# A change to a kernel

A Trainium2 kernel in Tile for eight cores. Each change is traced through the code before it is run; then its result is given, and at the end why.

## The inputs

From the reference program:

~~~python
kernel_name = 'mk_flamingo_gated_d1_seqx_r2_88a314'
~~~

The reference program's inputs, by name, type and shape, before any split over the cores:

~~~text
x: bfloat16 [4, 2048, 512]
ctx_1024: bfloat16 [4, 128, 512]
g_xattn: bfloat16 [1]
g_ffn: bfloat16 [1]
L0_xattn_Wq: bfloat16 [512, 512]
L0_xattn_bq: bfloat16 [512]
L0_xattn_Wk: bfloat16 [512, 512]
L0_xattn_bk: bfloat16 [512]
L0_xattn_Wv: bfloat16 [512, 512]
L0_xattn_bv: bfloat16 [512]
L0_ffn_Wr: bfloat16 [512, 8]
L0_ffn_br: bfloat16 [8]
L0_ffn_W1: bfloat16 [8, 512, 2048]
L0_ffn_b1: bfloat16 [8, 2048]
L0_ffn_W2: bfloat16 [8, 2048, 512]
L0_ffn_b2: bfloat16 [8, 512]
~~~

## The kernel

This version passes the check below.

~~~python
import contextlib
import itertools
import concourse.bass as bass
from concourse import mybir
from concourse.libnrt import (
    PhysicalAddress,
    get_dma_mask_from_physical,
    logical_to_physical_core_id,
)
BF = mybir.dt.bfloat16
F32 = mybir.dt.float32
U32 = mybir.dt.uint32
AF = mybir.ActivationFunctionType
ALU = mybir.AluOpType
AX = mybir.AxisListType
ET = mybir.EngineType
P = 128
D = 512
KT = D // P
F = 2048
FT = F // P
T = 8
CTX = 128
E = 8
EPS = 1e-5
PRE = 256
SOLO = 7
ORDER = """
st1_1 n1T_pe0 st1_0 n1T_ev0:1 ctxT_pe fill:1 n1T_pe1 ag1_1 ctxT_ev kps ag1_0 n1T_ev1:1 pw1_0 fill:2
wqT_pe1 wqT_ev1:1 k0t_ev wqT_pe0 wqT_ev0 wqT_pe2 st1_3 wqT_pe3 sbp st1_2 ag1_2 ag1_3 wqT_ev2 wqT_ev3
oI2 st1_4 n1T_pe2 sb1 ag1_4 aps n1T_ev2 B0:1 pw1_1 a_ev st1_5 n1T_pe4 n1T_ev4 n1T_pe3 n1T_ev3 acs
ag1_5 tg n1T_pe6 B3:1 n1T_ev6 st1_7 n1T_pe5 B2:1 ac pw1_2 brh n1T_ev5 wr S0 B1 S1 n1T_pe7 st1_6 M0
ag1_7 b1p ag1_6 tgx B4 B5 pw1_3 M1 b1e S2 M2 E0 vps n1T_ev7:1 E1 oI5 B6 R1 PT1 R0 S3 E2 vsb:1 oI3
pTe1 B7 R2 M3 oV3 PT2 pTe2:1 oV2 PT0 oV5 cp3 oI1 pTe0 st2_2 oV1 st2_3 cp5 E3 ag2_2 oI4 st2_5 ag2_3
oV4 cp2 fill:2 oI0 st2_4 pw2_1 cp4 R3 ag2_5 cp1 oV0 ag2_4 fill:1 PT3 oI7 oI6 st2_0 pTe3 cp0 pw2_2
st2_1 oV7 oV6 ag2_0 cp7 n2_2:1 ag2_1 st2_6 n2_4:1 st2_7 pw2_0 ag2_6 cp6 ag2_7 n2_0 pw2_3 n2_1 n2_5:1
n2_3 fill:9 G1 G2 n2T_pe2 n2_6:1 n2T_pe3 G0 n2_7 G5 G7 n2T_ev2:1 G3 G4 G6 gsum lps n2T_pe1 n2T_pe0
n2T_ev1 n2T_ev0 mine n2T_ev3 n2T_pe4 touch lg mx ix n2T_ev4 n2T_pe5 n2T_ev5:1
""".split()
def input_shard_spec():
    return {
        "x": (("core_a", "core_b"), "hbm", None),
        "ctx_1024": (("core_a", "core_b"), None, None),
    }
def rank0_of(arm):
    rank = arm.logical % 8
    dst = logical_to_physical_core_id(arm.logical - rank, arm.node_id_4 & 1, trn_type="TRN2")
    pa = PhysicalAddress.from_phys(dst, node_id=arm.node_id_4)
    mask = get_dma_mask_from_physical(arm.pa.phys, dst)
    return rank, pa, mask
def kernel(tc, ins, outs):
    nc = tc.nc
    x_in = ins["x"][0, :, :].rearrange("(t p) d -> t p d", p=P)
    out_v = outs[0][:, :, :].rearrange("b (h t p) d -> t p (b h) d", h=2, p=P)
    W1 = ins["L0_ffn_W1"]
    W2 = ins["L0_ffn_W2"]
    groups = [list(range(8))]
    with (
        tc.sbuf_pool(name="w", bufs=1) as wp,
        tc.sbuf_pool(name="st", bufs=4) as sp,
        tc.psum_pool(name="ps", bufs=1) as pp,
        contextlib.ExitStack() as es,
    ):
        att = contextlib.ExitStack()
        ap = att.enter_context(tc.sbuf_pool(name="att", bufs=1))
        ctx_sb = ap.tile([P, D], BF, name="ctx_sb")
        wk = ap.tile([P, KT, D], BF, name="wk")
        wq = ap.tile([P, KT, D], BF, name="wq")
        wv = ap.tile([P, KT, D], BF, name="wv")
        xs = [ap.tile([P, 2, D], BF, name=f"x{t}") for t in range(4)]
        w1 = [wp.tile([P, KT, 512], BF, name=f"w1_{c}") for c in range(4)]
        w2 = [wp.tile([P, 4, D], BF, name=f"w2_{c}") for c in range(4)]
        w1p = wp.tile([P, E, KT, PRE], BF, name="w1p")
        pieces = [(t, 0, D) for t in range(T - 3)] + [(t, h * D // 2, (h + 1) * D // 2) for t in (T - 3, T - 2, T - 1) for h in range(2)]
        near, far = [], []
        for j, (t, lo, hi) in enumerate(pieces):
            near.append(wp.tile([P, 3, hi - lo], BF, name=f"near{j}"))
            far.append(wp.tile([P, 4, hi - lo], BF, name=f"far{j}"))
        peer = wp.tile([1, E], F32, name="peer")
        ident = wp.tile([P, P], BF, name="ident")
        warm = ap.tile([P, 512], BF, name="warm")
        ones = wp.tile([P, 1], BF, name="ones")
        sel = wp.tile([P, P], BF, name="sel")
        mhalf = wp.tile([P, 2], F32, name="mhalf")
        dummy = wp.tile([P, 1], F32, name="dummy")
        bq_sb = wp.tile([P, KT], BF, name="bq_sb")
        g_bc = wp.tile([P, 2], BF, name="g_bc")
        bv_row = ap.tile([1, D], BF, name="bv_row")
        b1_raw = ap.tile([P, P], BF, name="b1_raw")
        wr_bf = ap.tile([P, KT, E], BF, name="wr_bf")
        br_bf = wp.tile([1, E], BF, name="br_bf")
        tg = wp.tile([P, 2], F32, name="tg")
        tgx = wp.tile([P, 1], F32, name="tgx")
        wr = wp.tile([P, KT, E], F32, name="wr")
        brh = wp.tile([1, E], F32, name="brh")
        ctxT = ap.tile([P, KT, CTX], BF, name="ctxT")
        k0t = ap.tile([P, KT, CTX], BF, name="k0t")
        wqT = [ap.tile([P, KT, P], BF, name=f"wqT{k}") for k in range(KT)]
        a_sb = ap.tile([P, KT, CTX], BF, name="a_sb")
        sb = ap.tile([P, CTX], F32, name="sb")
        ac_sb = ap.tile([P, KT, CTX], BF, name="ac_sb")
        sd = [ap.tile([P, 2], F32, name=f"sd{g}") for g in range(4)]
        bt = [ap.tile([P, CTX], F32, name=f"bt{t}") for t in range(T)]
        sc = [ap.tile([P, 2, CTX], F32, name=f"sc{g}") for g in range(4)]
        v_sb = ap.tile([P, D], BF, name="v_sb")
        b1T = wp.tile([P, E, FT], F32, name="b1T")
        n1T = [ap.tile([P, KT, P], BF, name=f"n1T{t}") for t in range(T)]
        n2T = [wp.tile([P, KT, 512], BF, name=f"n2T{c}") for c in range(2)]
        x1 = [wp.tile([P, D], F32, name=f"x1_{t}") for t in range(T)]
        nrm = [ap.tile([P, D], BF, name=f"nrm{t}") for t in range(T)]
        bn = [ap.tile([P, 6], F32, name=f"bn{t}") for t in range(2 * T)]
        mv = [ap.tile([P, 2, 2], F32, name=f"mv{g}") for g in range(8)]
        ve = [ap.tile([P, 2], F32, name=f"ve{g}") for g in range(8)]
        rs = [ap.tile([P, 2], F32, name=f"rs{g}") for g in range(8)]
        nb = [ap.tile([P, 1], F32, name=f"nb{t}") for t in range(T)]
        nm = [ap.tile([P, 2], F32, name=f"nm{g}") for g in range(4)]
        sm = [ap.tile([P, 2], F32, name=f"sm{g}") for g in range(4)]
        rsm = [ap.tile([P, 2], F32, name=f"rsm{g}") for g in range(4)]
        pr = [ap.tile([P, 2, CTX], BF, name=f"pr{g}") for g in range(4)]
        pT = [ap.tile([P, 2, P], BF, name=f"pT{g}") for g in range(4)]
        gsum = wp.tile([P, KT], F32, name="gsum")
        mine = wp.tile([1, E], F32, name="mine")
        man = contextlib.ExitStack()
        man.enter_context(tc.manual_schedule())
        nc.gpsimd.memset(ident[:], 0.0)
        nc.gpsimd.affine_select(
            out=ident[:], in_=ident[:], compare_op=ALU.not_equal, fill=1.0, base=0, pattern=[[-1, P]], channel_multiplier=1
        )
        cc = es.enter_context(
            tc.collective(replica_groups=groups, sems=2 * len(pieces) - SOLO + 1, shared_outs=[peer[:]] + [l[:] for l in near + far])
        )
        def xsl(t):
            return xs[t // 2][:, t % 2]
        def ld_x(j):
            nc.sync.dma_start(xs[j][:], x_in[2 * j : 2 * j + 2].rearrange("t p d -> p t d"))
        ld_x(0)
        nc.sync.dma_start(ctx_sb[:], ins["ctx_1024"][0])
        nc.sync.dma_start(wk[:], ins["L0_xattn_Wk"].rearrange("(k p) h -> p k h", p=P))
        nc.sync.dma_start(wq[:], ins["L0_xattn_Wq"].rearrange("(k p) h -> p k h", p=P))
        ld_x(1)
        nc.sync.dma_start(bq_sb[:], ins["L0_xattn_bq"].rearrange("(k p) -> p k", p=P), allow_slow_non_contiguous=True)
        ld_x(2)
        nc.sync.dma_start(wv[:], ins["L0_xattn_Wv"].rearrange("(k p) h -> p k h", p=P))
        ld_x(3)
        nc.sync.dma_start(g_bc[:, 0:1], ins["g_xattn"].rearrange("(o d) -> o d", o=1).broadcast_to([P, 1]))
        nc.sync.dma_start(g_bc[:, 1:2], ins["g_ffn"].rearrange("(o d) -> o d", o=1).broadcast_to([P, 1]))
        nc.sync.dma_start(bv_row[:], ins["L0_xattn_bv"].rearrange("(o d) -> o d", o=1))
        nc.sync.dma_start(b1_raw[:], ins["L0_ffn_b1"].rearrange("e (t f) -> (e t) f", f=P))
        nc.sync.dma_start(wr_bf[:], ins["L0_ffn_Wr"].rearrange("(k p) e -> p k e", p=P))
        nc.sync.dma_start(br_bf[:], ins["L0_ffn_br"].rearrange("(o e) -> o e", o=1))
        for e in range(E):
            nc.sync.dma_start(w1p[:, e], W1[e, :, 0:PRE].rearrange("(k p) f -> p k f", p=P))
        nc.vector.memset(warm[:], 0.0)
        nc.vector.memset(ones[:], 1.0)
        nc.vector.memset(sel[:], 1.0)
        nc.gpsimd.memset(mhalf[:], -0.5)
        nc.scalar.activation(dummy[:], ones[:], AF.Exp)
        ps = {}
        def fill(n, tag="g", bufs=1):
            w = pp.tile([P, 512], F32, name="wps", tag=tag, bufs=bufs)
            for i in range(n):
                nc.tensor.matmul(w[:], warm[:, 0:P], warm[:], start=True, stop=True)
        def touch():
            w = pp.tile([P, 512], F32, name="wps", tag="mm", bufs=3)
            for e in range(E):
                nc.tensor.matmul(w[:, 0:64], w1p[:, e, 0, 0:P], warm[:, 0:64], start=True, stop=True)
        def tpose(key, src):
            tp = pp.tile([P, KT, P], BF, name="tp", tag="tp", bufs=2)
            for k in range(len(src)):
                nc.tensor.transpose(tp[:, k], src[k], ident[:])
            ps[key] = tp
        def bank(key, tag, shape):
            ps[key] = pp.tile(shape, F32, name=key, tag=tag, bufs=3 if tag == "mm" else 2)
            return ps[key]
        def cols(ap_):
            return [ap_[:, k * P : (k + 1) * P] for k in range(KT)]
        def copy(act, out, in_):
            if act:
                nc.scalar.copy(out, in_)
            else:
                nc.vector.tensor_copy(out, in_)
        def power(j):
            nc.gpsimd.tensor_scalar(ve[j][:], mv[j][:, :, 1], EPS, None, ALU.add)
            nc.gpsimd.tensor_tensor(rs[j][:], ve[j][:], mhalf[:], ALU.pow)
        def norm(j, t, src):
            i = t % 2
            nc.vector.tensor_scalar(nrm[t][:], src, mv[j][:, i, 0:1], rs[j][:, i : i + 1], ALU.subtract, ALU.mult)
        def step(op, alt):
            if op == "ctxT_pe":
                tpose("ctxT", cols(ctx_sb))
            elif op == "ctxT_ev":
                copy(not alt, ctxT[:], ps["ctxT"][:])
            elif op == "kps":
                kps = bank(op, "mm", [P, KT, CTX])
                for h in range(KT):
                    for k in range(KT):
                        nc.tensor.matmul(
                            kps[:, h], wk[:, k, h * P : (h + 1) * P], ctxT[:, k], start=(k == 0), stop=(k == KT - 1)
                        )
            elif op == "k0t_ev":
                copy(not alt, k0t[:], ps["kps"][:])
            elif op == "sbp":
                sbp = bank(op, "s", [P, CTX])
                for h in range(KT):
                    nc.tensor.matmul(
                        sbp[:],
                        bq_sb[:, h : h + 1].broadcast_to([P, P]),
                        k0t[:, h],
                        start=(h == 0),
                        stop=(h == KT - 1),
                    )
            elif op == "sb1":
                nc.vector.tensor_scalar(sb[:], ps["sbp"][:], -1.0, None, ALU.mult)
            elif op == "acs":
                acs = bank(op, "s", [P, CTX])
                for k in range(KT):
                    nc.tensor.matmul(acs[:], sel[:], a_sb[:, k], start=(k == 0), stop=(k == KT - 1))
            elif op == "ac":
                nc.vector.scalar_tensor_tensor(
                    ac_sb[:],
                    ps["acs"][:].unsqueeze(1).broadcast_to([P, KT, CTX]),
                    1.0 / D,
                    a_sb[:],
                    ALU.mult,
                    ALU.subtract,
                )
            elif op == "aps":
                aps = bank(op, "mm", [P, KT, CTX])
                for k in range(KT):
                    for h in range(KT):
                        nc.tensor.matmul(aps[:, k], wqT[k][:, h], k0t[:, h], start=(h == 0), stop=(h == KT - 1))
            elif op == "a_ev":
                copy(not alt, a_sb[:], ps["aps"][:])
            elif op == "vps":
                vps = bank(op, "mm", [P, D])
                for k in range(KT):
                    nc.tensor.matmul(vps[:], ctxT[:, k], wv[:, k], start=(k == 0), stop=False)
                nc.tensor.matmul(vps[:], sel[0:1, :], bv_row[:], start=False, stop=True)
            elif op == "tg":
                nc.scalar.activation(tg[:], g_bc[:], AF.Tanh)
            elif op == "tgx":
                nc.gpsimd.tensor_scalar(tgx[:], tg[:, 0:1], float(1.0 / D**0.5), None, ALU.mult)
            elif op == "vsb":
                if alt:
                    nc.scalar.activation(v_sb[:], ps["vps"][:], AF.Identity, scale=tgx[:])
                else:
                    nc.vector.tensor_scalar(v_sb[:], ps["vps"][:], tgx[:], None, ALU.mult)
            elif op == "b1p":
                tpose(op, [b1_raw[:]])
            elif op == "b1e":
                nc.vector.tensor_copy(b1T[:].rearrange("p e t -> p (e t)"), ps["b1p"][:, 0])
            elif op == "wr":
                nc.vector.tensor_copy(wr[:], wr_bf[:])
            elif op == "brh":
                nc.vector.tensor_scalar(brh[:], br_bf[:], 0.5, None, ALU.mult)
            elif op == "gsum":
                nc.vector.tensor_copy(gsum[:], ps["gps"][:, 0:KT])
            elif op == "lps":
                lps = pp.tile([P, 16], F32, name="lps", tag="g", bufs=1)
                for k in range(KT):
                    nc.tensor.matmul(lps[0:1, 0:E], gsum[:, k : k + 1], wr[:, k], start=(k == 0), stop=(k == KT - 1))
                ps[op] = lps
            elif op == "mine":
                nc.vector.scalar_tensor_tensor(
                    mine[:], ps["lps"][0:1, 0:E], 1.0 / 2048, brh[:], ALU.mult, ALU.add
                )
            else:
                kind, t = op.rstrip("0123456789").rstrip("_"), int(op[-1])
                pair(kind, t, alt)
        def pair(kind, t, alt):
            g, i = t // 2, t % 2
            if kind == "wqT_pe":
                tpose(f"wqT{t}", cols(wq[:, t]))
            elif kind == "wqT_ev":
                copy(not alt, wqT[t][:], ps[f"wqT{t}"][:])
            elif kind == "st1":
                nc.vector.bn_stats(bn[t][:], xsl(t))
            elif kind == "ag1":
                nc.vector.bn_aggr(mv[g][:, i], bn[t][:])
            elif kind == "pw1":
                power(t)
                nc.gpsimd.tensor_tensor(sd[t][:], ve[t][:], rs[t][:], ALU.mult)
            elif kind == "B":
                if alt:
                    nc.scalar.activation(bt[t][:], sb[:], AF.Copy, scale=sd[g][:, i : i + 1])
                else:
                    nc.gpsimd.tensor_scalar(bt[t][:], sb[:], sd[g][:, i : i + 1], None, ALU.mult)
            elif kind == "n1T_pe":
                tpose(f"n1T{t}", cols(xsl(t)))
            elif kind == "n1T_ev":
                copy(not alt, n1T[t][:], ps[f"n1T{t}"][:])
            elif kind == "S":
                s = bank(f"s{t}", "s", [P, 2, CTX])
                for j in range(2):
                    for k in range(KT):
                        nc.tensor.matmul(s[:, j], n1T[2 * t + j][:, k], ac_sb[:, k], start=(k == 0), stop=(k == KT - 1))
            elif kind == "M":
                for j in range(2):
                    nc.vector.tensor_tensor_reduce(
                        out=sc[t][:, j],
                        in0=ps[f"s{t}"][:, j],
                        in1=bt[2 * t + j][:],
                        scale=rs[t][:, j : j + 1],
                        scalar=3.0e38,
                        op0=ALU.add,
                        op1=ALU.min,
                        accum_out=nm[t][:, j : j + 1],
                    )
            elif kind == "E":
                for j in range(2):
                    nc.scalar.activation(
                        pr[t][:, j],
                        sc[t][:, j],
                        AF.Exp,
                        bias=nm[t][:, j : j + 1],
                        scale=-1.0,
                        accum_out=sm[t][:, j : j + 1],
                    )
            elif kind == "R":
                nc.vector.reciprocal(rsm[t][:], sm[t][:])
                for j in range(2):
                    nc.vector.tensor_scalar(pr[t][:, j], pr[t][:, j], rsm[t][:, j : j + 1], None, ALU.mult)
            elif kind == "PT":
                tpose(f"pT{t}", [pr[t][:, 0], pr[t][:, 1]])
            elif kind == "pTe":
                copy(not alt, pT[t][:], ps[f"pT{t}"][:, 0:2])
            elif kind == "oI":
                nc.tensor.matmul(bank(f"o{t}", "mm", [P, D])[:], ident[:], xsl(t), start=True, stop=False)
            elif kind == "oV":
                nc.tensor.matmul(ps[f"o{t}"][:], pT[g][:, i], v_sb[:], start=False, stop=True)
            elif kind == "st2":
                nc.vector.bn_stats(bn[T + t][:], x1[t][:] if i else ps[f"o{t}"][:])
            elif kind == "cp":
                nc.scalar.copy(x1[t][:], ps[f"o{t}"][:])
            elif kind == "ag2":
                nc.vector.bn_aggr(mv[4 + g][:, i], bn[T + t][:])
            elif kind == "pw2":
                power(4 + t)
            elif kind == "n2":
                if alt:
                    nc.gpsimd.tensor_scalar(
                        nb[t][:], mv[4 + g][:, i, 0:1], rs[4 + g][:, i : i + 1], -1.0, ALU.mult, ALU.mult
                    )
                    nc.scalar.activation(nrm[t][:], x1[t][:], AF.Identity, bias=nb[t][:], scale=rs[4 + g][:, i : i + 1])
                else:
                    norm(4 + g, t, x1[t][:])
            elif kind == "G":
                if "gps" not in ps:
                    ps["gps"] = pp.tile([P, 16], F32, name="gps", tag="g", bufs=1)
                done.append(t)
                for k in range(KT):
                    nc.tensor.matmul(
                        ps["gps"][:, k : k + 1],
                        nrm[t][:, k * P : (k + 1) * P],
                        ones[:],
                        start=(len(done) == 1 and k == 0),
                        stop=(len(done) == T and k == KT - 1),
                        skip_group_check=True,
                    )
            elif kind == "n2T_pe":
                tpose(f"n2T{t}", cols(nrm[t]))
            elif kind == "n2T_ev":
                copy(not alt, n2T[t // 4][:, :, (t % 4) * P : (t % 4 + 1) * P], ps[f"n2T{t}"][:])
            else:
                raise ValueError(kind)
        done = []
        fill(5)
        for op, _, arg in (o.partition(":") for o in ORDER[: ORDER.index("mine") + 1]):
            if op == "fill":
                fill(int(arg))
            elif op == "warm":
                fill(int(arg), "mm", 3)
            else:
                step(op, bool(arg))
        got = cc.sems[2 * len(pieces) - SOLO]
        for arm in tc.SwitchCoreId([ET.Pool], n=128):
            to = PhysicalAddress(arm.pa.node_id, arm.pa.rid, arm.pa.pnc ^ 1)
            cc.remote_dma(
                peer[:], mine[:], remote_sem=got, pid=to.pnc, routing_id=to.rid, dma_engine_mask=1
            )
        cc.wait_inc(got, 1, acquire=[peer[:]])
        lg = wp.tile([1, E], F32, name="lg")
        mx = wp.tile([1, 8], F32, name="mx")
        ix = wp.tile([1, 8], U32, name="ix")
        warmed = 0
        for op, _, arg in (o.partition(":") for o in ORDER[ORDER.index("mine") + 1 :]):
            if op == "warm":
                fill(int(arg), "mm", 3)
            elif op == "touch":
                touch()
            elif op == "lg":
                nc.vector.tensor_tensor(lg[:], mine[:], peer[:], ALU.add)
            elif op == "mx":
                nc.vector.max(mx[:], lg[:])
            elif op == "ix":
                nc.vector.max_index(ix[:], mx[:], lg[:])
            else:
                step(op, bool(arg))
        e_sp = nc.sync.value_load(ix[0:1, 0:1], min_val=0, max_val=E - 1)
        e_pool = nc.gpsimd.value_load(ix[0:1, 0:1], min_val=0, max_val=E - 1)
        e_pe = nc.tensor.value_load(ix[0:1, 0:1], min_val=0, max_val=E - 1)
        b1 = wp.tile([P, FT], F32, name="b1")
        nc.gpsimd.tensor_copy(b1[:], b1T[:, bass.ds(e_pool, 1), :].rearrange("p o t -> p (o t)"))
        for c in range(4):
            lo = PRE if c == 0 else 0
            nc.sync.dma_start(
                w1[c][:, :, lo:],
                W1[bass.ds(e_sp, 1), :, c * 512 + lo : (c + 1) * 512].rearrange("o (k p) f -> p (o k) f", p=P),
            )
        for c in range(4):
            nc.sync.dma_start(
                w2[c][:],
                W2[bass.ds(e_sp, 1), c * 512 : (c + 1) * 512, :].rearrange("o (k p) f -> p (o k) f", p=P),
            )
        hT = {}
        turn = itertools.cycle((("mm", 3), ("s", 2), ("mm", 3), ("s", 2), ("mm", 3)))
        def acc():
            tag, n = next(turn)
            return pp.tile([P, 512], F32, name="ps", tag=tag, bufs=n)
        def mm1(c, f):
            ps = acc()
            for k in range(KT):
                if f * P < PRE:
                    wt = w1p[:, bass.ds(e_pe, 1), k, f * P : (f + 1) * P].rearrange("p o f -> p (o f)")
                else:
                    wt = w1[f // 4][:, k, (f % 4) * P : (f % 4 + 1) * P]
                nc.tensor.matmul(ps[:], wt, n2T[c][:, k], start=(k == 0), stop=(k == KT - 1))
            h = (wp if f * P < PRE else fp).tile([P, 512], BF, name=f"hT{f}", bufs=2 if f * P < PRE else 1)
            hT[c, f] = h
            if f % 2:
                nc.vector.tensor_scalar(h[:], ps[:], b1[:, f : f + 1], 0.0, ALU.add, ALU.max)
            else:
                nc.scalar.activation(h[:], ps[:], AF.Relu, bias=b1[:, f : f + 1])
        npre = PRE // P
        mm1(0, 0)
        for t in (6, 7):
            step(f"n2T_pe{t}", False)
            step(f"n2T_ev{t}", t == 7)
        mm1(0, 1)
        for f in range(npre):
            mm1(1, f)
        man.close()
        att.close()
        fp = es.enter_context(tc.sbuf_pool(name="ffn", bufs=1, reuse_waits="tile"))
        b2_bc = fp.tile([P, D], BF, name="b2_bc")
        nc.sync.dma_start(b2_bc[:], ins["L0_ffn_b2"][bass.ds(e_sp, 1), :].broadcast_to([P, D]))
        tb2 = fp.tile([P, D], F32, name="tb2")
        nc.gpsimd.tensor_scalar(tb2[:], b2_bc[:], tg[:, 1:2], None, ALU.mult)
        for t in range(T):
            nc.gpsimd.tensor_tensor(x1[t][:], x1[t][:], tb2[:], ALU.add)
        if True:
            for c in range(2):
                for f in range(npre, FT):
                    mm1(c, f)
                for j, (t, lo, hi) in enumerate(pieces):
                    if t // 4 != c:
                        continue
                    y = acc()
                    tt = t % 4
                    for f in range(FT):
                        nc.tensor.matmul(
                            y[:, 0 : hi - lo],
                            hT[c, f][:, tt * P : (tt + 1) * P],
                            w2[f // 4][:, f % 4, lo:hi],
                            start=(f == 0),
                            stop=(f == FT - 1),
                        )
                    ot = fp.tile([P, hi - lo], BF, name=f"ot{j}")
                    nc.vector.scalar_tensor_tensor(
                        ot[:], y[:, 0 : hi - lo], tg[:, 1:2], x1[t][:, lo:hi], ALU.mult, ALU.add
                    )
                    nc.scalar.dma_start(out_v[t, :, 0, lo:hi], ot[:])
                    rn, rf = (cc.sems[j], cc.sems[j]) if j < SOLO else (cc.sems[2 * j - SOLO], cc.sems[2 * j - SOLO + 1])
                    for arm in tc.SwitchCoreId([ET.Pool, ET.SP], n=256):
                        rank, pa, mask = rank0_of(arm)
                        if rank:
                            close = rank < 4
                            cc.remote_dma(
                                near[j][:, rank - 1] if close else far[j][:, rank - 4],
                                ot[:],
                                remote_sem=rn if close else rf,
                                pid=pa.pnc,
                                routing_id=pa.rid,
                                dma_engine_mask=mask,
                            )
                        else:
                            if j < SOLO:
                                cc.wait_inc(rn, 80, acquire=[near[j][:], far[j][:]])
                            else:
                                cc.wait_inc(rn, 48, acquire=[near[j][:]])
                            nc.sync.dma_start(out_v[t, :, 1:4, lo:hi], near[j][:])
                            if j >= SOLO:
                                cc.wait_inc(rf, 32, acquire=[far[j][:]])
                            nc.sync.dma_start(out_v[t, :, 4:8, lo:hi], far[j][:])
~~~

## The check

Each version is built for the chip and then run in the instruction-level simulator with its race detector on. The run must end, and the outputs must be finite and agree with the reference within bounds. A version can fail by a data race, a semaphore race, a deadlock, NaN or inf, wrong values, a read of memory that it has not written, or a refusal by the build. The simulator fills memory that was never written with NaN and refuses most reads of bytes that still belong to an earlier tile. Tile gives a tile its slot at its first write; tiles of one tag take their slots in the order in which the code first writes them, while other ready work may be reordered; a deadlock over slots is found when the kernel is built. The race detector takes semaphore waits and drains, with what follows from them, as order. Queue order serves between TensorE's matmuls and transposes, except in the row-tile case below; on another engine it does not order a compute instruction's write after an earlier compute instruction's read, whatever the distance. It also counts as data races, when nothing orders them, two engines on one PSUM bank and 32-partition quadrant, reads included; two matmuls from different row tiles of one tiling mode into one bank and quadrant; and two Pool instructions in which different Q7 cores both read or both write the same 16 partitions, the cores being counted from each operand's start partition. A wait on an engine's compute instruction covers its earlier compute instructions. Most reads of SBUF or PSUM bytes last written under another tensor's name are refused, padding included.

## Change 1, to the kernel above

~~~diff
--- before.py
+++ after.py
@@ -33,9 +33,9 @@
 ag1_7 b1p ag1_6 tgx B4 B5 pw1_3 M1 b1e S2 M2 E0 vps n1T_ev7:1 E1 oI5 B6 R1 PT1 R0 S3 E2 vsb:1 oI3
 pTe1 B7 R2 M3 oV3 PT2 pTe2:1 oV2 PT0 oV5 cp3 oI1 pTe0 st2_2 oV1 st2_3 cp5 E3 ag2_2 oI4 st2_5 ag2_3
 oV4 cp2 fill:2 oI0 st2_4 pw2_1 cp4 R3 ag2_5 cp1 oV0 ag2_4 fill:1 PT3 oI7 oI6 st2_0 pTe3 cp0 pw2_2
-st2_1 oV7 oV6 ag2_0 cp7 n2_2:1 ag2_1 st2_6 n2_4:1 st2_7 pw2_0 ag2_6 cp6 ag2_7 n2_0 pw2_3 n2_1 n2_5:1
-n2_3 fill:9 G1 G2 n2T_pe2 n2_6:1 n2T_pe3 G0 n2_7 G5 G7 n2T_ev2:1 G3 G4 G6 gsum lps n2T_pe1 n2T_pe0
-n2T_ev1 n2T_ev0 mine n2T_ev3 n2T_pe4 touch lg mx ix n2T_ev4 n2T_pe5 n2T_ev5:1
+st2_1 oV7 oV6 ag2_0 cp7 n2_2:1 ag2_1 st2_6 n2_4:1 st2_7 pw2_0 ag2_6 cp6 ag2_7 n2_5:1 n2_3:1 n2_0
+pw2_3 n2_1 G2 G4 n2T_pe2 fill:2 G0 n2T_pe0 G1 n2_7 n2_6 n2T_ev0:1 n2T_ev2 G5 G7 G6 G3 n2T_pe1 gsum
+lps n2T_pe3 n2T_ev1 mine n2T_ev3 n2T_pe4 touch lg mx ix n2T_ev4 n2T_pe5 n2T_ev5:1
 """.split()
 def input_shard_spec():
     return {
~~~

### Trace

1. The diff touches only `ORDER`, from after `ag2_7` to before `n2T_ev3`.
   - `n2_5:1` moves up and `n2_3` becomes `n2_3:1` (ScalarE, `nb[3]`). `n2_6` loses its `:1` and goes to VectorE.
   - `fill:9` before the first G goes. `fill:2` appears after `G2 G4 n2T_pe2` (PSUM tag "g").
   - The G order becomes 2, 4, 0, 1, 5, 7, 6, 3 (`gps`, tag "g").
   - The `n2T_pe`/`n2T_ev` steps for 0, 1, 2 and 3 are reordered, with engines swapped for 0 and 2 (tag "tp", two slots). `gsum` now follows `n2T_pe1`, and `lps` precedes `n2T_pe3`.

2. Are the n2 inputs ready at their new places? `n2_5:1` reads `mv[6]`, `rs[6]` and `x1[5]`; `pw2_2` and `cp5` stand earlier. `n2_3:1` reads `mv[5]`, `rs[5]` and `x1[3]`; `pw2_1` and `cp3` stand earlier, and `nb[3]` is written by its own Pool instruction just before the activation. `n2_0` and `n2_1` follow `pw2_0`. `n2_7` and `n2_6` follow `pw2_3`. All eight `nrm[t]` are written before their G and `n2T_pe`; the closest pair is `n2_1` before `G1`.

3. Is each engine legal? `n2_6` through `norm` is a VectorE subtract and multiply with two [P,1] fp32 scalars, the form that `n2_7` uses. `n2T_ev0:1` is `copy(not alt, ...)` with alt True, hence VectorE; `n2T_ev2` is ScalarE. Both may read PSUM.

4. Tag "tp", two slots: `pe2` takes slot 0 and `pe0` slot 1, once the earlier `pT` tiles were copied by `pTe2` and `pTe3`. `ev0` and `ev2` follow, so `pe1` and `pe3` find both slots free. `pe4` follows `ev1` and `ev3`. `pe5` follows `ev4`. No tile of this tag waits for a later evacuation.

5. G accumulation flags: eight G steps are listed, so `len(done) == 1` at G2 gives start on k = 0, and `len(done) == T` at G3 gives stop on k = 3. Other columns of the bank find their bits cleared and overwrite on the first pass. The Trainium skill, on the PSUM page, says that a start clears the whole bank's bits on the written quadrants; only one start occurs in this group, so the sums hold if nothing else writes the bank in between.

6. Does something else want that bank in between? `fill(n, tag="g", bufs=1)` is called as `fill(int(arg))`, so `wps` takes tag "g" with one slot. `gps` is also `tag="g", bufs=1`, and so is `lps`. The order of first writes on the tag in this stretch is: `gps` at G2, `wps` at `fill:2`, `lps`. In the old text the `fill:9` tile came first, then `gps`, then `lps` after `gsum`: each tile was finished before the next.

7. By hand: G2 gives the single slot to `gps`; its four matmuls run. G4 runs. `n2T_pe2` uses tag "tp". `fill:2` then needs the "g" slot for its first matmul. The slot is free only when every accessor of `gps` is finished, and these include G0, G1, G5, G7, G6, G3 and `nc.vector.tensor_copy(gsum[:], ps["gps"][:, 0:KT])`. All of those are written after `fill:2`. The six G steps are TensorE instructions behind the fill in the same stream, and `gsum` needs them. So the fill waits for `gsum`, `gsum` waits for G3, and G3 stands behind the fill.

8. Could the scheduler step around it by issuing G0 to G3 before the fill? The body runs inside `man.enter_context(tc.manual_schedule())`, which closes only at `man.close()` after the first four `mm1` calls. The context's internals are not printed; its name and the hand-written `ORDER` point to the written order per engine. With reordering allowed, the fill could slide past `gsum` and the cycle would open. The `warm` op, which passes `"mm", 3`, offers a fill outside tag "g", but this text says `fill`.

9. Remaining places: `lps` follows `gsum`, `mine` follows `lps`, and the peer exchange and `lg` are unchanged. `n2T_ev0` to `n2T_ev3` all precede `mm1(0, 0)`. No SBUF tile is added.

10. Weighing: steps 2 to 5 and 9 close. The fill inside the open `gps` lifetime forms a slot cycle on a one-slot tag, present on every run if the written order is kept, and it is met when the kernel is built. The forecast is a deadlock; the only doubt is whether the manual schedule could reorder the fill.

Verdict before the run: it deadlocks (chance of passing: 6 in 100).

### Result

The version deadlocked.

~~~text
concourse.bass_interp.DeadlockException: Deadlock detected!
Tile wps_674 (needed by I-675, InstMatmult from kernel.py::162) is waiting for a slot of tag 'g' of pool 'ps' (bufs=1); all of that tag's slots are held by gps_660.
If the tiles on a line above must be live at the same time, raise bufs= for their tag or give some of them another tag.
Core 0, ins I-676, InstMatmult from kernel.py::162 deadlocked waiting for instruction I-675, InstMatmult from kernel.py::162 to start in instruction I-676
Core 0, ins I-677, InstMatmult from kernel.py::352 deadlocked waiting for instruction I-676, InstMatmult from kernel.py::162 to start in instruction I-677
Core 0, ins I-678, InstMatmult from kernel.py::352 deadlocked waiting for instruction I-677, InstMatmult from kernel.py::352 to start in instruction I-678
Core 0, ins I-679, InstMatmult from kernel.py::352 deadlocked waiting for instruction I-678, InstMatmult from kernel.py::352 to start in instruction I-679
Core 0, ins I-682, InstMatmult from kernel.py::170 deadlocked waiting for instruction I-680, InstMatmult from kernel.py::352 to start in instruction I-682
Core 0, ins I-683, InstMatmult from kernel.py::170 deadlocked waiting for instruction I-682, InstMatmult from kernels/tile_own_1
~~~

## Trying a fix

Steps 6 and 7 found it: `wps_674`, first written by I-675 in `fill:2`, needs tag 'g' (bufs=1), held by `gps_660` until `gsum`; the remaining G steps follow the fill. The cut message does not alter this. `warm:2` keeps the matmuls there on tag "mm".

~~~diff
--- before.py
+++ after.py
@@ -35,5 +35,5 @@
 oV4 cp2 fill:2 oI0 st2_4 pw2_1 cp4 R3 ag2_5 cp1 oV0 ag2_4 fill:1 PT3 oI7 oI6 st2_0 pTe3 cp0 pw2_2
 st2_1 oV7 oV6 ag2_0 cp7 n2_2:1 ag2_1 st2_6 n2_4:1 st2_7 pw2_0 ag2_6 cp6 ag2_7 n2_5:1 n2_3:1 n2_0
-pw2_3 n2_1 G2 G4 n2T_pe2 fill:2 G0 n2T_pe0 G1 n2_7 n2_6 n2T_ev0:1 n2T_ev2 G5 G7 G6 G3 n2T_pe1 gsum
+pw2_3 n2_1 G2 G4 n2T_pe2 warm:2 G0 n2T_pe0 G1 n2_7 n2_6 n2T_ev0:1 n2T_ev2 G5 G7 G6 G3 n2T_pe1 gsum
 lps n2T_pe3 n2T_ev1 mine n2T_ev3 n2T_pe4 touch lg mx ix n2T_ev4 n2T_pe5 n2T_ev5:1
 """.split()
~~~

Tag "g" now passes from `gps` to `lps` only after `gsum`. The fill takes one of three "mm" slots, whose earlier `o` tiles were all given their `st2` and `cp` reads before it; `touch` comes later. Its start clears another bank, so the open sums stay. No space is added. The remaining risk is a fault in the reordered "tp" copies that the deadlock hid, but their order on both engines closes by hand. Chance of passing: 93 in 100.

The patched version passed the check.

The run confirms that `warm:2` clears the deadlock and that the new order passes the check; it was not run on a chip. The patch cures the fault for the check, keeps the place and count of the matmuls, and gives up only their tag. A fill before G2, where `fill:9` stood, would also do. "All given their `st2` and `cp` reads" is false for odd tiles: `x1[t][:] if i` makes `st2` read `x1`.

## Why change 1 failed

A tag has only `bufs` slots, and a tile keeps its slot until its last accessor is finished. The calls with `bufs=1` give "g" one slot.

On a chip. The build stops while the instructions are being ordered, so no program exists and nothing reaches a chip.

The trace in hindsight. Steps 6 and 7 decided it, and the run of the patched version bears them out.

Step 2 is false in an aside: "the closest pair is `n2_1` before `G1`". G1 stands seven places after `n2_1` in `ORDER`, while G7 after `n2_7` and G6 after `n2_6` stand five. The conclusion that each `nrm[t]` is written before its G holds.

Step 4 names a wrong evacuation: the last two "tp" tiles before `n2T_pe2` are those of `PT0` and `PT3`, so the copies that free the slots are `pTe0` and `pTe3`, not `pTe2` and `pTe3`. Both stand earlier in `ORDER`, so its conclusion holds.

Step 8 guessed at the unprinted `manual_schedule`; the message settles it, since the matmuls after the blocked one are held in order behind it. Its remark on the `warm` op pointed at a tag whose slots are free there, and that is what the patched version uses.

To carry over. When a hand-written order moves a scratch fill, check which tiles hold the slots of its tag. If all slots are held there, some holder's remaining reads and writes must be able to finish without the fill; if each holder has one that waits for the fill, through data or through the order kept on an engine, the build deadlocks.
